# Start-up reordering in the two-layer kernel: DMA issue order on the sync queue, constant rows of the query stack, placement of GpSimd memsets, and warm-up length

A Trainium2 kernel in raw Bass, reviewed for correctness before it was run.

## The reference

~~~python
import numpy as np
import jax
import jax.numpy as jnp
def _softmax(x, axis=-1):
    return jax.nn.softmax(x, axis=axis)
def _gelu(x):
    return jax.nn.gelu(x, approximate=True)
def _silu(x):
    return jax.nn.silu(x)
def _sigmoid(x):
    return jax.nn.sigmoid(x)
def _layernorm(x, axis=-1, eps=1e-05):
    m = jnp.mean(x, axis=axis, keepdims=True)
    v = jnp.var(x, axis=axis, keepdims=True)
    return (x - m) / jnp.sqrt(v + eps)
def _scatter_add(tgt, idx, src, axis=0):
    return tgt.at[idx].add(src)
def _segment_sum(src, seg, n):
    return jax.ops.segment_sum(src, seg, n)
kernel_name = 'mk_seq_preln_d2_jaxref_r8_2a11ef'
def setup_inputs(seed: int=0):
    np.random.seed(seed)
    _w = jnp.asarray
    def _L0_attn_setup():
        import math
        import jax, jax.numpy as jnp
        import numpy as np
        NUM_HEAD = 16
        def get_slopes(n):
            def pow2(n):
                start = 2 ** (-2 ** (-(math.log2(n) - 3)))
                return [start * start ** i for i in range(n)]
            if math.log2(n).is_integer():
                return pow2(n)
            c = 2 ** math.floor(math.log2(n))
            return pow2(c) + get_slopes(2 * c)[0::2][:n - c]
        key = jax.random.key(seed)
        ks = jax.random.split(key, 9)
        B, T, C = (2, 256, 256)
        x = jax.random.normal(ks[0], (B, T, C), dtype=jnp.float32)
        std = 0.02
        Wq = std * jax.random.normal(ks[1], (C, C), dtype=jnp.float32)
        Wk = std * jax.random.normal(ks[2], (C, C), dtype=jnp.float32)
        Wv = std * jax.random.normal(ks[3], (C, C), dtype=jnp.float32)
        Wo = 0.02 / np.sqrt(2 * 24) * jax.random.normal(ks[4], (C, C), dtype=jnp.float32)
        bq = jnp.zeros((C,), jnp.float32)
        bk = jnp.zeros((C,), jnp.float32)
        bv = jnp.zeros((C,), jnp.float32)
        bo = jnp.zeros((C,), jnp.float32)
        return {'x': x, 'Wq': Wq, 'bq': bq, 'Wk': Wk, 'bk': bk, 'Wv': Wv, 'bv': bv, 'Wo': Wo, 'bo': bo}
    _L0_attn_in = _L0_attn_setup()
    def _L0_ffn_setup():
        import jax, jax.numpy as jnp
        import numpy as np
        DIM = 256
        HID = 704
        ZERO_POINT = 128.0
        def _qlinear(x, wq, scale):
            W = (wq.astype(jnp.float32) - ZERO_POINT) * scale[:, None]
            return jnp.einsum('bsd,hd->bsh', x, W)
        key = jax.random.key(seed)
        ks = jax.random.split(key, 7)
        B, S = (4, 256)
        sg = jax.random.uniform(ks[1], (HID,)) * (0.02 / np.sqrt(DIM)) + 0.0001
        su = jax.random.uniform(ks[3], (HID,)) * (0.02 / np.sqrt(DIM)) + 0.0001
        sd = jax.random.uniform(ks[5], (DIM,)) * (0.02 / np.sqrt(HID)) + 0.0001
        return {'x': jax.random.normal(ks[0], (B, S, DIM), dtype=jnp.float32), 'wq_gate': jax.random.randint(ks[2], (HID, DIM), 0, 32, dtype=jnp.int32), 's_gate': sg, 'wq_up': jax.random.randint(ks[4], (HID, DIM), 0, 32, dtype=jnp.int32), 's_up': su, 'wq_down': jax.random.randint(ks[6], (DIM, HID), 0, 32, dtype=jnp.int32), 's_down': sd}
    _L0_ffn_in = _L0_ffn_setup()
    def _L1_attn_setup():
        import jax, jax.numpy as jnp
        import numpy as np
        NH = 16
        key = jax.random.key(seed)
        ks = jax.random.split(key, 5)
        B, T, D = (2, 256, 256)
        scale = 0.02
        return {'x': jax.random.normal(ks[0], (B, T, D), dtype=jnp.float32), 'Wq': jax.random.normal(ks[1], (D, D), dtype=jnp.float32) * scale, 'Wk': jax.random.normal(ks[2], (D, D), dtype=jnp.float32) * scale, 'Wv': jax.random.normal(ks[3], (D, D), dtype=jnp.float32) * scale, 'Wo': jax.random.normal(ks[4], (D, D), dtype=jnp.float32) * scale}
    _L1_attn_in = _L1_attn_setup()
    def _L1_ffn_setup():
        import jax, jax.numpy as jnp
        import numpy as np
        B, S, H, I = (1, 64, 256, 768)
        def _quantized_matmul(x, w, scale):
            wq = w.astype(jnp.float8_e4m3fn).astype(x.dtype)
            y = jnp.einsum('bsi,io->bso', x, wq)
            return y * scale
        key = jax.random.key(seed)
        ks = jax.random.split(key, 7)
        return {'x': jax.random.normal(ks[0], (B, S, H), dtype=jnp.float32), 'gate_w': jax.random.normal(ks[1], (H, I), dtype=jnp.float32) * 0.02, 'up_w': jax.random.normal(ks[2], (H, I), dtype=jnp.float32) * 0.02, 'down_w': jax.random.normal(ks[3], (I, H), dtype=jnp.float32) * 0.02, 'gate_scale': jax.random.uniform(ks[4], (I,), dtype=jnp.float32, minval=0.5, maxval=1.5), 'up_scale': jax.random.uniform(ks[5], (I,), dtype=jnp.float32, minval=0.5, maxval=1.5), 'down_scale': jax.random.uniform(ks[6], (H,), dtype=jnp.float32, minval=0.5, maxval=1.5)}
    _L1_ffn_in = _L1_ffn_setup()
    _d = {'L0_attn_x': _L0_attn_in['x'], 'L0_attn_Wq': _L0_attn_in['Wq'], 'L0_attn_bq': _L0_attn_in['bq'], 'L0_attn_Wk': _L0_attn_in['Wk'], 'L0_attn_bk': _L0_attn_in['bk'], 'L0_attn_Wv': _L0_attn_in['Wv'], 'L0_attn_bv': _L0_attn_in['bv'], 'L0_attn_Wo': _L0_attn_in['Wo'], 'L0_attn_bo': _L0_attn_in['bo'], 'L0_ffn_wq_gate': _L0_ffn_in['wq_gate'], 'L0_ffn_s_gate': _L0_ffn_in['s_gate'], 'L0_ffn_wq_up': _L0_ffn_in['wq_up'], 'L0_ffn_s_up': _L0_ffn_in['s_up'], 'L0_ffn_wq_down': _L0_ffn_in['wq_down'], 'L0_ffn_s_down': _L0_ffn_in['s_down'], 'L1_attn_Wq': _L1_attn_in['Wq'], 'L1_attn_Wk': _L1_attn_in['Wk'], 'L1_attn_Wv': _L1_attn_in['Wv'], 'L1_attn_Wo': _L1_attn_in['Wo'], 'L1_ffn_gate_w': _L1_ffn_in['gate_w'], 'L1_ffn_up_w': _L1_ffn_in['up_w'], 'L1_ffn_down_w': _L1_ffn_in['down_w'], 'L1_ffn_gate_scale': _L1_ffn_in['gate_scale'], 'L1_ffn_up_scale': _L1_ffn_in['up_scale'], 'L1_ffn_down_scale': _L1_ffn_in['down_scale']}
    _x0 = _d['L0_attn_x']
    _d['L0_attn_x'] = jax.random.normal(jax.random.fold_in(jax.random.key(seed), 1), (1, 1024, 256), dtype=_x0.dtype)
    del _x0
    return _d
def reference(L0_attn_x, L0_attn_Wq, L0_attn_bq, L0_attn_Wk, L0_attn_bk, L0_attn_Wv, L0_attn_bv, L0_attn_Wo, L0_attn_bo, L0_ffn_wq_gate, L0_ffn_s_gate, L0_ffn_wq_up, L0_ffn_s_up, L0_ffn_wq_down, L0_ffn_s_down, L1_attn_Wq, L1_attn_Wk, L1_attn_Wv, L1_attn_Wo, L1_ffn_gate_w, L1_ffn_up_w, L1_ffn_down_w, L1_ffn_gate_scale, L1_ffn_up_scale, L1_ffn_down_scale):
    def _L0_attn_ref(x, Wq, bq, Wk, bk, Wv, bv, Wo, bo):
        import math
        import jax, jax.numpy as jnp
        import numpy as np
        NUM_HEAD = 16
        def get_slopes(n):
            def pow2(n):
                start = 2 ** (-2 ** (-(math.log2(n) - 3)))
                return [start * start ** i for i in range(n)]
            if math.log2(n).is_integer():
                return pow2(n)
            c = 2 ** math.floor(math.log2(n))
            return pow2(c) + get_slopes(2 * c)[0::2][:n - c]
        B, T, C = x.shape
        H = NUM_HEAD
        D = C // H
        slopes = jnp.asarray(get_slopes(H), dtype=jnp.float32)
        def split_heads(y):
            return y.reshape(B, T, H, D).transpose(0, 2, 1, 3)
        q = split_heads(x @ Wq + bq)
        k = split_heads(x @ Wk + bk)
        v = split_heads(x @ Wv + bv)
        attn = jnp.einsum('bhqd,bhkd->bhqk', q, k) / jnp.sqrt(jnp.float32(D))
        alibi = slopes[:, None, None] * (jnp.arange(T, dtype=jnp.float32) - (T - 1))[None, None, :]
        attn = attn + alibi
        causal = jnp.tril(jnp.ones((T, T), dtype=bool))[None, None]
        attn = jnp.where(causal, attn, jnp.finfo(jnp.float32).min)
        p = jax.nn.softmax(attn, axis=-1)
        o = jnp.einsum('bhqk,bhkd->bhqd', p, v).transpose(0, 2, 1, 3).reshape(B, T, C)
        return o @ Wo + bo
    def _L0_ffn_ref(x, wq_gate, s_gate, wq_up, s_up, wq_down, s_down):
        import jax, jax.numpy as jnp
        import numpy as np
        DIM = 256
        HID = 704
        ZERO_POINT = 128.0
        def _qlinear(x, wq, scale):
            W = (wq.astype(jnp.float32) - ZERO_POINT) * scale[:, None]
            return jnp.einsum('bsd,hd->bsh', x, W)
        gate = _qlinear(x, wq_gate, s_gate)
        gate = jax.nn.silu(gate)
        up = _qlinear(x, wq_up, s_up)
        return _qlinear(gate * up, wq_down, s_down)
    def _L1_attn_ref(x, Wq, Wk, Wv, Wo):
        import jax, jax.numpy as jnp
        import numpy as np
        NH = 16
        B, T, D = x.shape
        hd = D // NH
        q = (x @ Wq.T).reshape(B, T, NH, hd).transpose(0, 2, 1, 3)
        k = (x @ Wk.T).reshape(B, T, NH, hd).transpose(0, 2, 1, 3)
        v = (x @ Wv.T).reshape(B, T, NH, hd).transpose(0, 2, 1, 3)
        att = jnp.einsum('bhtd,bhsd->bhts', q, k) / jnp.sqrt(jnp.asarray(hd, x.dtype))
        neg = jnp.finfo(att.dtype).min
        mask = jnp.triu(jnp.full((T, T), neg, dtype=att.dtype), k=1)
        att = att + mask
        w = jax.nn.softmax(att, axis=-1)
        z = jnp.einsum('bhts,bhsd->bhtd', w, v)
        z = z.transpose(0, 2, 1, 3).reshape(B, T, D)
        return z @ Wo.T
    def _L1_ffn_ref(x, gate_w, up_w, down_w, gate_scale, up_scale, down_scale):
        import jax, jax.numpy as jnp
        import numpy as np
        B, S, H, I = (1, 64, 256, 768)
        def _quantized_matmul(x, w, scale):
            wq = w.astype(jnp.float8_e4m3fn).astype(x.dtype)
            y = jnp.einsum('bsi,io->bso', x, wq)
            return y * scale
        gate = jax.nn.silu(_quantized_matmul(x, gate_w, gate_scale))
        up = _quantized_matmul(x, up_w, up_scale)
        fuse = gate * up
        return _quantized_matmul(fuse, down_w, down_scale)
    x = L0_attn_x
    x = x + _L0_attn_ref(_layernorm(x, axis=-1), L0_attn_Wq, L0_attn_bq, L0_attn_Wk, L0_attn_bk, L0_attn_Wv, L0_attn_bv, L0_attn_Wo, L0_attn_bo)
    x = x + _L0_ffn_ref(_layernorm(x, axis=-1), L0_ffn_wq_gate, L0_ffn_s_gate, L0_ffn_wq_up, L0_ffn_s_up, L0_ffn_wq_down, L0_ffn_s_down)
    x = x + _L1_attn_ref(_layernorm(x, axis=-1), L1_attn_Wq, L1_attn_Wk, L1_attn_Wv, L1_attn_Wo)
    x = x + _L1_ffn_ref(_layernorm(x, axis=-1), L1_ffn_gate_w, L1_ffn_up_w, L1_ffn_down_w, L1_ffn_gate_scale, L1_ffn_up_scale, L1_ffn_down_scale)
    return x
_drawn_inputs = setup_inputs
def setup_inputs(seed=0):
    import zlib
    import numpy as np
    out = dict(_drawn_inputs(seed))
    spreads = {'L0_attn_bq': (0.0, 0.8),
     'L0_attn_bk': (0.0, 0.8),
     'L0_attn_bv': (0.0, 0.8),
     'L0_attn_bo': (0.0, 0.1)}
    factors = {'L0_attn_Wq': 8.0,
     'L0_attn_Wk': 8.0,
     'L0_attn_Wv': 8.0,
     'L0_attn_Wo': 8.0,
     'L0_ffn_s_gate': 8.0,
     'L0_ffn_s_up': 8.0,
     'L0_ffn_s_down': 8.0,
     'L1_attn_Wq': 8.0,
     'L1_attn_Wk': 8.0,
     'L1_attn_Wv': 4.018,
     'L1_attn_Wo': 4.317,
     'L1_ffn_gate_scale': 5.343,
     'L1_ffn_up_scale': 6.178,
     'L1_ffn_down_scale': 5.998}
    for name, (base, spread) in spreads.items():
        noise = np.random.default_rng([zlib.crc32(name.encode()), seed]).standard_normal(out[name].shape)
        drawn = base * np.exp(spread * noise) if base else spread * noise
        out[name] = jnp.asarray(drawn.astype(out[name].dtype))
    for name, factor in factors.items():
        out[name] = (out[name] * factor).astype(out[name].dtype)
    return out
~~~

## The kernel before

This version passed the check below.

Parts that the change does not touch are left out, as marked.

~~~python
from contextlib import ExitStack
import numpy as np
import concourse.bass as bass
from concourse import mybir
P = 128
T, C = 1024, 256
NH, HD = 16, 16
HID0, HID1 = 704, 768
NT = T // P
CH = 512
NC = T // CH
CJ = C // P
G = 4
NG = NH // G
TPC = CH // P
LAYERS = 2
HT = 6
STRIP = 32
NEG = -3.0e38
EPS = 1e-5
COL_BV = 0
COL_S0 = COL_BV + CJ
COL_SD0 = COL_S0 + 2 * HT
COL_S1 = COL_SD0 + CJ
N_COLS = COL_S1 + 2 * HT
ZERO_POINT = 128.0
SCALE = float(HD) ** -0.5
F32, BF16, FP16, I32 = mybir.dt.float32, mybir.dt.bfloat16, mybir.dt.float16, mybir.dt.int32
ALU = mybir.AluOpType
ACT = mybir.ActivationFunctionType
AX_X = mybir.AxisListType.X
Q_PARTS = (0, 0, 0, 1, 1, 2)
K_PARTS = (2, 0, 1, 0, 1, 0)
QK_ROWS = len(Q_PARTS) * HD
ALIBI_ROWS = (3, 0)
MAX_ROWS = 2
X_PIECES = (slice(0, 2), slice(2, TPC), slice(TPC, NT))
TAIL_GAP = 32
K_MAX = [QK_ROWS + a for a in ALIBI_ROWS]
K_EXP = [k + MAX_ROWS for k in K_MAX]
def qk_job(n):
    return n // 2 % CJ, n // (2 * CJ), n % 2
N_QK = CJ * NC * 2
def hid_rows(layer, ht):
    return min(P, (HID0, HID1)[layer] - ht * P)
def ring_a_jobs():
    jobs = []
    for L in range(LAYERS):
        if L == 0:
            jobs.append(("bqk_cols",))
        jobs += [("xnT", L, t) for t in range(TPC)]
        jobs += [("xnT", L, t) for t in range(TPC, NT)]
        if L == 0:
            jobs.append(("cols",))
        jobs += [("v", L, t) for t in range(NT)]
        if L == 0:
            jobs += [(w, k) for w in ("gateT", "upT", "downT") for k in range(HT // 2)]
            jobs += [("w1T", m) for m in range(4)]
        jobs += [("onT", L, t) for t in range(NT)]
        gates = [("gate", L, c, ht) for c in range(NC) for ht in range(HT)]
        turns = [("ffnT", L, t) for t in range(NT)] if L == 0 else []
        jobs += turns[0:TPC] + gates[0:1] + turns[TPC:] + gates[1:]
    return jobs
def ring_b_jobs():
    jobs = []
    for L in range(LAYERS):
        jobs += [("qk", L, n) for n in range(N_QK)]
        if L == 0:
            jobs.append(("bias",))
        for t in range(NT + 2):
            if t < NT:
                jobs.append(("on", L, t))
            if t >= 2:
                jobs.append(("wo", L, t - 2))
        ups = [("up", L, c, ht) for c in range(NC) for ht in range(HT)]
        turns = [("ffnT", L, t) for t in range(NT)] if L == 1 else []
        jobs += turns[0:TPC] + ups[0:1] + turns[TPC:] + ups[1:]
        jobs += [("down", L, t) for t in range(NT)]
    return jobs
A_AT = {job: n for n, job in enumerate(ring_a_jobs())}
B_AT = {job: n for n, job in enumerate(ring_b_jobs())}
def max_items(c):
    items = []
    if c > 0:
        items += [(qt, 0, (h,), 0, CH * c) for qt in range(TPC) for h in range(G)]
    for qt in reversed(range(TPC)):
        keys = P * (qt + 1)
        per = CH // keys
        items += [(qt, 1, tuple(range(h, h + per)), CH * c, keys) for h in range(0, G, per)]
    return items
CGS = [(0, 0), (1, 0), (2, 0), (0, 1), (1, 1), (2, 1), (3, 1), (3, 0)]
N_CG = len(CGS)
M_BANKS = 3
T_LAG = 2
TURN_AHEAD = 5
FIRST_HALF_AFTER = 5
QK_FIRST = 2
WARM = 60
COLS_BEFORE = 4
V_FIRST = (5, 2)
FIRST_TURN_AHEAD = 7
FFN0_AFTER = 2
W1_AFTER = 4
FIRST_MAX_BEFORE = 6
PV_LAG = 1
W8_DOWN_AT = 3
def attention_order():
    entries = []
    waiting = []
    for cg in range(N_CG):
        for n, it in enumerate(max_items(CGS[cg][1])):
            entries.append(("max", cg, it))
            if waiting and n == T_LAG:
                entries.append(("turn", waiting.pop()))
        waiting.append(cg)
    entries.append(("turn", waiting.pop()))
    order, done = [], 0
    def upto(n):
        nonlocal done
        while done < min(n, len(entries)):
            order.append(entries[done])
            done += 1
    turned = {e[1]: n + 1 for n, e in enumerate(entries) if e[0] == "turn"}
    def wide(s):
        cg, kt = exp_steps()[s]
        return (CH - max(kt * P - CGS[cg][1] * CH, 0)) / CH
    at, needed = 0.0, []
    for s, (cg, kt) in enumerate(exp_steps()):
        if kt == 0:
            needed.append((at, turned[cg] + (TURN_AHEAD if cg else FIRST_TURN_AHEAD)))
        at += wide(s)
    def pace(w):
        here = max(y for x, y in needed if x <= w)
        for x0, y0 in needed:
            for x1, y1 in needed:
                if x0 <= w < x1:
                    here = max(here, y0 + (y1 - y0) * (w - x0) / (x1 - x0))
        return int(here)
    at = 0.0
# ... lines 140 to 142 left out
        upto(pace(at + 0.25 * wide(s)))
        order.append(("exp", s, 1))
        upto(pace(at + 0.5 * wide(s)))
        if s >= PV_LAG:
            order.append(("pv", s - PV_LAG))
        at += wide(s)
    upto(len(entries))
    for s in range(len(exp_steps()) - PV_LAG, len(exp_steps())):
        order.append(("pv", s))
    return order
def exp_steps():
    return [(cg, kt) for cg in range(N_CG) for kt in range(TPC * (CGS[cg][1] + 1))]
STEPS = exp_steps()
ORDER = attention_order()
N_MAX = sum(e[0] in ("max", "turn") for e in ORDER)
LAST_STEP = {cg: max(s for s, x in enumerate(STEPS) if x[0] == cg) for cg in range(N_CG)}
def step_span(s):
    cg, kt = STEPS[s]
    g, c = CGS[cg]
    return g, c, kt, max(kt * P - c * CH, 0), kt * P >= c * CH
STEEP = [h for h in range(NH) if (P - 1) * 2.0 ** (-0.5 * (h + 1)) > 80.0]
TRI = [s for s in range(len(STEPS)) if step_span(s)[4]]
TRI_AT = {s: n for n, s in enumerate(TRI)}
N_TRI = len(TRI)
def alibi_tail():
    bf16 = mybir.dt.np(BF16)
    start = 2.0 ** -0.5
    slopes = np.array([start * start ** i for i in range(NH)], np.float32)
    bias = slopes[:, None] * (np.arange(T, dtype=np.float32) - np.float32(T - 1))[None, :]
    rest = bias.astype(np.float32) / np.float32(SCALE)
    rows = []
    for _ in range(3):
        part = rest.astype(bf16)
        rows.append(part)
        rest = rest - part.astype(np.float32)
    rows += [np.ones((NH, T), bf16)] * (MAX_ROWS + ALIBI_ROWS[0])
    apart = np.zeros((len(rows), NH * NC, CH + TAIL_GAP), bf16)
    apart[:, :, 0:CH] = np.stack(rows).reshape(len(rows), NH * NC, CH)
    return apart
def two_layer_kernel(nc, a, out, tail):
    with ExitStack() as ctx:
        def sb(name, shape, dt):
            return ctx.enter_context(nc.sbuf_tensor(name, shape, dt))
        def sem(name):
            return ctx.enter_context(nc.semaphore(name))
        ps = ctx.enter_context(nc.psum_tensor("ps", [P, 8, CH], F32))
        x = sb("x", [P, NT, C], F32)
        xn = sb("xn", [P, NT, C], F32)
        xnT = sb("xnT", [P, CJ, T], F32)
        xhl = xnT[:, :, :].bitcast(FP16).rearrange("p j (s t) -> p j s t", s=2)
        parts = sb("parts", [P, 4, 3, CH], BF16)
        rest = sb("rest", [P, 2, CH], F32)
        qS = sb("qS", [P, NC, NH, CH], BF16)
        kS = sb("kS", [P, NH, T], BF16)
        v1 = sb("v1", [P, NT, NH, 2 * HD], F32)
        prob = sb("prob", [P, 3, G, CH], F32)
        oT = sb("oT", [P, NG, T], F32)
        onT = sb("onT", [P, 2, CJ, P], F32)
        rec = sb("rec", [P, 2, NH], F32)
        mx = sb("mx", [P, 2, TPC, G, 2], F32)
        mm = sb("mm", [P, 2, TPC * G], F32)
        mneg = sb("mneg", [P, 2, 2, G, TPC], BF16)
        mT = sb("mT", [2 * G * TPC, 2, P], BF16)
        w0 = sb("w0", [P, 4, CJ, C], F32)
        w1r = oT[:, :, :].rearrange("p g t -> p (g t)")[:, 0:4 * CJ * C].rearrange(
            "p (m j i) -> p m j i", m=4, j=CJ)
        w1T = sb("w1T", [P, 4, CJ, C], F32)
        bqk_rows = sb("bqk_rows", [2 * CJ, P], F32)
        bqk = sb("bqk", [P, 2, CJ], F32)
        col_rows = sb("col_rows", [N_COLS, P], F32)
        cols = sb("cols", [P, N_COLS], F32)
        bv = cols[:, COL_BV:COL_BV + CJ]
        s0 = cols[:, COL_S0:COL_S0 + 2 * HT].rearrange("p (m k) -> p m k", m=2)
        sd0 = cols[:, COL_SD0:COL_SD0 + CJ]
        s1 = cols[:, COL_S1:COL_S1 + 2 * HT].rearrange("p (m k) -> p m k", m=2)
        bo = sb("bo", [P, C], F32)
        flat = prob[:, :, :, :].rearrange("p r g q -> p (r g q)")
        after_lead = 2 * HT * C + CJ * HID0
        slot_words = 3 * CH // 2
        in_xn = xn[:, :, :].rearrange("p t i -> p (t i)")
        def half_words(words):
            return words.bitcast(BF16).rearrange("p (r q) -> p r q", r=3)
        part_slots = [parts[:, n] for n in range(4)]
        part_slots += [half_words(flat[:, after_lead + n * slot_words:after_lead + (n + 1) * slot_words]) for n in range(2)]
        part_slots += [half_words(in_xn[:, n * slot_words:(n + 1) * slot_words]) for n in range(2)]
        g0 = flat[:, 0:2 * HT * C].rearrange("p (m k i) -> p m k i", m=2, k=HT)
        d0 = flat[:, 2 * HT * C:2 * HT * C + CJ * HID0].rearrange("p (j i) -> p j i", j=CJ)
        gu0T = sb("gu0T", [P, 2, CJ, HID0], F32)
        d0T = sb("d0T", [P, HT, C], F32)
        w8 = oT[:, :, :].rearrange("p g t -> p (g t)")[:, 0:CJ * HID1]
        w8m = oT[:, :, :].rearrange("p g t -> p (g t)")[:, CJ * HID1:2 * CJ * HID1]
        w8_down = [parts[:, 2 * n:2 * n + 2].rearrange("p n r q -> p (n r q)").bitcast(F32) for n in range(2)]
        gu1 = sb("gu1", [P, 2, CJ, HID1], FP16)
        w0p = gu1[:, :, :, :].rearrange("p m j i -> p (m j i)").bitcast(F32)[:, 0:2 * CJ * C].rearrange(
            "p (m j i) -> p m j i", m=2, j=CJ)
        d1 = w0[:, :, :, :].rearrange("p m j i -> p (m j i)").bitcast(BF16)[:, 0:HT * C].rearrange("p (k i) -> p k i", k=HT)
        sd1 = sb("sd1", [P, C], F32)
        stats = sb("stats", [P, NT, 6], F32)
        mv = sb("mv", [P, NT, 2], F32)
        ve = sb("ve", [P, NT], F32)
        rstd = sb("rstd", [P, NT], F32)
        nhalf = sb("nhalf", [P, NT], F32)
        warm = sb("warm", [P, 1], F32)
        ident = sb("ident", [P, P], F32)
        identb = sb("identb", [P, P], BF16)
        mask_q = sb("mask_q", [P, P], BF16)
        mask_k = sb("mask_k", [P, P], BF16)
        q_flat = qS[:, :, :, :].rearrange("p c h t -> p (c h t)")
        q_chunks = q_flat.rearrange("p (n t) -> p n t", t=CH)
        k_chunks = kS[:, :, :].rearrange("p h t -> p (h t)").rearrange("p (n t) -> p n t", t=CH)
        fT = q_flat.bitcast(F32)[:, 0:HT * T].rearrange("p (k t) -> p k t", k=HT)
        f3 = [q_flat[:, n * HT * T:(n + 1) * HT * T].rearrange("p (k t) -> p k t", k=HT) for n in range(2)] + [kS[:, 0:HT]]
        f_whole, f_rest = prob[:, :, 0], prob[:, :, 1]
        y = prob[:, :, 2, 0:C]
        sg = rest
        bqk_dims = rest[0:2 * CJ, 0, 0:P]
        x_in = [sem(f"x_in{n}") for n in range(len(X_PIECES))]
        w0_in, wvo_in = [sem(f"w0_in{m}") for m in range(2)], sem("wvo_in")
        w0_turned, bqk_turned = sem("w0_turned"), sem("bqk_turned")
        b0_in, bo_in = sem("b0_in"), sem("bo_in")
        rows_zero, rows_in = sem("rows_zero"), sem("rows_in")
        w1_in = sem("w1_in")
        ffn0_in, ffn0d_in = sem("ffn0_in"), sem("ffn0d_in")
        ffn1s_in = sem("ffn1s_in")
        w8_in = sem("w8_in")
        tail_in = sem("tail_in")
        a_full, a_free = sem("a_full"), sem("a_free")
        b_full, b_free = sem("b_full"), sem("b_free")
        s_full, s_free = sem("s_full"), sem("s_free")
        m_full, m_free = sem("m_full"), sem("m_free")
        tri_done = sem("tri_done")
        ones_v = sem("ones_v")
        pv_done, o_taken = sem("pv_done"), sem("o_taken")
        consts, consts_step = sem("consts"), sem("consts_step")
        stats_done, rstd_done, xn_done = sem("stats_done"), sem("rstd_done"), sem("xn_done")
        rstd_step = sem("rstd_step")
        dve_step = sem("dve_step")
        hi_done, mid_done, lo_done = sem("hi_done"), sem("mid_done"), sem("lo_done")
        stacked = [sem(f"stacked{n}") for n in range(N_QK)]
        mneg_done, mT_done = sem("mneg_done"), sem("mT_done")
        m_stacked = [sem(f"m_stacked{k}") for k in range(2)]
        ones_k = sem("ones_k")
        ffn0_w = sem("ffn0_w")
        w8_exp, w8_round = sem("w8_exp"), sem("w8_round")
        bo_done = sem("bo_done")
        x_biased = sem("x_biased")
        f_done = sem("f_done")
        fx_hi = sem("fx_hi")
        f_hi, f_left, f_mid, f_lo = sem("f_hi"), sem("f_left"), sem("f_mid"), sem("f_lo")
        y_done = sem("y_done")
        x_final = sem("x_final")
        stored = sem("stored")
        ctx.enter_context(nc.allow_non_contiguous_dma(reason="biases and scales, a few elements per partition"))
        block = ctx.enter_context(nc.Block())
        N_STEP = len(STEPS)
        def attn_w(L, m):
            if L == 0:
                return w0p[:, m] if m < 2 else w0[:, m]
            return w1T[:, m]
        def by_dim(row):
            return row.rearrange("p (m h d) -> p m d h", m=CJ, d=HD)
        def dim_first(row):
            return row.rearrange("p (m d h) -> p m d h", m=CJ, d=HD)
        @block.sync
        def _(sp):
            xin = a["L0_attn_x"].rearrange("o (t p) c -> p (o t) c", p=P)
            for piece, tiles in zip(x_in, X_PIECES):
                sp.dma_start(x[:, tiles, :], xin[:, tiles, :]).then_inc(piece, 16)
            for m, n in ((2, "Wv"), (3, "Wo")):
                sp.dma_start(w0[:, m], a[f"L0_attn_{n}"].rearrange("(j p) o -> p j o", p=P)).then_inc(wvo_in, 16)
            full = HID0 // P
            sp.dma_start(k_chunks[QK_ROWS:K_EXP[0]], tail[0:ALIBI_ROWS[0] + MAX_ROWS, :, 0:CH]).then_inc(tail_in, 16)
            sp.dma_start(q_chunks[QK_ROWS:K_MAX[0]], tail[ALIBI_ROWS[0] + MAX_ROWS:, :, 0:CH]).then_inc(tail_in, 16)
            sp.wait_ge(rows_zero, 1)
            for m, n in enumerate(("gate", "up")):
                s, row = a[f"L0_ffn_s_{n}"], COL_S0 + m * HT
                sp.dma_start(col_rows[row:row + full], s[0:full * P].rearrange("(k p) -> k p", p=P)).then_inc(rows_in, 16)
                sp.dma_start(col_rows[row + full:row + HT, 0:HID0 - full * P], s[full * P:HID0].unsqueeze(0)).then_inc(rows_in, 16)
            for row, n in ((COL_SD0, "L0_ffn_s_down"), (COL_BV, "L0_attn_bv"),
                           (COL_S1, "L1_ffn_gate_scale"), (COL_S1 + HT, "L1_ffn_up_scale")):
                whole = a[n].rearrange("(k p) -> k p", p=P)
                sp.dma_start(col_rows[row:row + whole.shape[0]], whole).then_inc(rows_in, 16)
            sp.dma_start(bo[:], a["L0_attn_bo"].unsqueeze(0).to_broadcast([P, C])).then_inc(bo_in, 16)
            def spread(L, k):
                mt, c, w = qk_job(k)
                heads = slice(mt * NH // CJ, (mt + 1) * NH // CJ)
                for part, done in enumerate((hi_done, mid_done, lo_done)):
                    sp.wait_ge(done, L * N_QK + k + 1)
                    for r, stands in enumerate((Q_PARTS, K_PARTS)[w]):
                        if stands == part:
                            rows = slice(r, QK_ROWS, len(Q_PARTS))
                            dst = qS[rows, c, heads, :] if w == 0 else kS[rows, heads, c * CH:(c + 1) * CH]
                            sp.dma_start(dst, part_slots[k][:, part]).then_inc(stacked[k], 16)
            def spread_max(L, cg):
                g, c = CGS[cg]
                sp.wait_ge(mT_done, L * N_CG + cg + 1)
                sp.dma_start(qS[K_MAX[L]:K_EXP[L], c, g * G:(g + 1) * G, :], mT[:, cg % 2, :]).then_inc(m_stacked[cg % 2], 16)
            for L in range(LAYERS):
                for k in range(N_QK):
                    if (L, k) == (0, FFN0_AFTER):
                        for m, n in enumerate(("gate", "up")):
                            w = a[f"L0_ffn_wq_{n}"]
                            sp.dma_start(g0[:, m, 0:full].bitcast(I32), w[0:full * P].rearrange("(k p) i -> p k i", p=P)).then_inc(ffn0_in, 16)
                            sp.dma_start(g0[0:HID0 - full * P, m, full].bitcast(I32), w[full * P:HID0]).then_inc(ffn0_in, 16)
                    if (L, k) == (0, W1_AFTER):
                        sp.dma_start(d0[:, :, :].bitcast(I32), a["L0_ffn_wq_down"].rearrange("(j p) i -> p j i", p=P)).then_inc(ffn0d_in, 16)
                        for m, n in enumerate(("Wq", "Wk", "Wv", "Wo")):
                            sp.dma_start(w1r[:, m], a[f"L1_attn_{n}"].rearrange("(j p) i -> p j i", p=P)).then_inc(w1_in, 16)
                    if k == FIRST_MAX_BEFORE:
                        spread_max(L, 0)
                    spread(L, k)
                for cg in range(1, N_CG):
                    spread_max(L, cg)
                if L == 0:
                    sp.wait_ge(pv_done, N_STEP)
                    sp.dma_start(k_chunks[K_MAX[1]:K_EXP[1]], tail[ALIBI_ROWS[0]:ALIBI_ROWS[0] + MAX_ROWS, :, 0:CH]).then_inc(ones_k, 16)
            yout = out.rearrange("o (t p) c -> p (o t) c", p=P)
            for t in range(NT):
                sp.wait_ge(x_final, t + 1)
                sp.dma_start(yout[:, t, :], x[:, t, :]).then_inc(stored, 16)
            sp.wait_ge(stored, 16 * NT)
        @block.gpsimd
        def _(pool):
            k = [0]
            def chain(ins):
                ins.then_inc(consts_step, 1)
                k[0] += 1
                pool.wait_ge(consts_step, k[0])
            nc.gpsimd.memset(nhalf[:], -0.5)
            nc.gpsimd.memset(ident[:], 0.0)
            nc.gpsimd.memset(identb[:], 0.0)
            nc.gpsimd.memset(mask_q[:], 0.0)
            chain(nc.gpsimd.memset(mask_k[:], 0.0))
            for m in (ident, identb):
                nc.gpsimd.affine_select(out=m[:], in_=m[:], compare_op=ALU.not_equal, fill=1.0, base=0,
                                        pattern=[[-1, P]], channel_multiplier=1)
            nc.gpsimd.affine_select(out=mask_q[:], in_=mask_q[:], compare_op=ALU.is_ge, fill=NEG, base=0,
                                    pattern=[[-1, P]], channel_multiplier=1)
            nc.gpsimd.affine_select(out=mask_k[:], in_=mask_k[:], compare_op=ALU.is_ge, fill=NEG, base=0,
                                    pattern=[[1, P]], channel_multiplier=-1).then_inc(consts, 1)
            nc.gpsimd.memset(v1[:, :, :, HD:2 * HD], 1.0).then_inc(ones_v, 1)
            def round_columns(w, top, dst, cols):
                chain(nc.gpsimd.tensor_scalar(top[:, cols], top[:, cols], 2.0 ** -6, 1.5 * 2.0 ** 20, ALU.max, ALU.mult))
                chain(nc.gpsimd.tensor_tensor(w[:, cols], w[:, cols], top[:, cols], ALU.add))
                chain(nc.gpsimd.tensor_tensor(w[:, cols], w[:, cols], top[:, cols], ALU.subtract))
                chain(nc.gpsimd.tensor_scalar(top[:, cols], w[:, cols], 0.55 * 2.0 ** 120, 0.0, ALU.mult, ALU.mult))
                return nc.gpsimd.tensor_tensor(dst[:, cols], w[:, cols], top[:, cols], ALU.add)
            def round_down(quarter):
                if quarter == 0:
                    pool.wait_ge(w8_exp, 3)
                wide = HT * C // NG
                ins = round_columns(w8_down[0], w8_down[1], d1[:, :, :].rearrange("p k i -> p (k i)"),
                                    slice(quarter * wide, (quarter + 1) * wide))
                if quarter == NG - 1:
                    ins.then_inc(w8_round, 1)
            def cut_triangles(L):
                for s in TRI:
                    g, c, kt, off, _ = step_span(s)
                    if L == 1 and c == NC - 1 and off == 0:
                        round_down(g)
                    n = L * N_STEP + s
                    for pair in range(G // 2):
                        pool.wait_ge(s_free, 2 * n + pair + 1)
                        square = prob[:, n % 3, 2 * pair:2 * pair + 2, off:off + P]
                        nc.gpsimd.affine_select(out=square, in_=square, compare_op=ALU.is_ge, fill=0.0, base=0,
                                                pattern=[[0, 2], [1, P]], channel_multiplier=-1).then_inc(tri_done, 1)
            def rstd_of(n):
                for pair in range(2 * n, 2 * n + 2):
                    tiles = slice(2 * (pair % 4), 2 * (pair % 4) + 2)
                    pool.wait_ge(stats_done, pair + 1)
                    nc.gpsimd.tensor_scalar(ve[:, tiles], mv[:, tiles, 1], EPS, None, ALU.add).then_inc(rstd_step, 1)
                    pool.wait_ge(rstd_step, pair + 1)
                    nc.gpsimd.tensor_tensor(rstd[:, tiles], ve[:, tiles], nhalf[:, tiles], ALU.pow).then_inc(rstd_done, 1)
            rstd_of(0)
            rstd_of(1)
            pool.wait_ge(rstd_done, 4)
            pool.wait_ge(ffn0_in, 16 * 4)
            pool.wait_ge(a_free, A_AT[("cols",)] + 1)
            for m in range(2):
                for ht in range(HT):
                    r = hid_rows(0, ht)
                    w = g0[0:r, m, ht]
                    if m * HT + ht and (r < P or ht == 0):
                        pool.wait_ge(ffn0_w, m * HT + ht)
                    nc.gpsimd.tensor_scalar(w, w.bitcast(I32), -ZERO_POINT, s0[0:r, m, ht:ht + 1], ALU.add, ALU.mult).then_inc(ffn0_w, 1)
            pool.wait_ge(ffn0_w, 2 * HT)
            pool.wait_ge(ffn0d_in, 16)
            for j in range(CJ):
                nc.gpsimd.tensor_scalar(d0[:, j], d0[:, j].bitcast(I32), -ZERO_POINT, sd0[:, j:j + 1], ALU.add, ALU.mult).then_inc(ffn0_w, 1)
            pool.dma_start(sd1[:], a["L1_ffn_down_scale"].unsqueeze(0).to_broadcast([P, C])).then_inc(ffn1s_in, 16)
            pool.wait_ge(xn_done, NT)
            pool.wait_ge(bo_done, 1)
            for t in range(NT):
                nc.gpsimd.tensor_tensor(x[:, t], x[:, t], bo[:], ALU.add).then_inc(x_biased, 1)
            cut_triangles(0)
            rstd_of(2)
            rstd_of(3)
            pool.wait_ge(ffn1s_in, 16)
            pool.wait_ge(b_full, B_AT["wo", 0, NT - 1] + 1)
            w8_src = [a["L1_ffn_gate_w"].rearrange("(j p) i -> p j i", p=P),
                      a["L1_ffn_up_w"].rearrange("(j p) i -> p j i", p=P),
                      a["L1_ffn_down_w"].rearrange("(k p) i -> p k i", p=P)]
            for n in range(2):
                if n:
                    pool.wait_ge(w8_round, n)
                pool.dma_start(w8.rearrange("p (j i) -> p j i", j=w8_src[n].shape[1]), w8_src[n]).then_inc(w8_in, 16)
                pool.wait_ge(w8_exp, n + 1)
                dst = gu1[:, n].rearrange("p j i -> p (j i)")
                round_columns(w8, w8m, dst, slice(0, CJ * HID1)).then_inc(w8_round, 1)
            rstd_of(4)
            rstd_of(5)
            for n in range(4):
# ... lines 455 to 459 left out
            for n in range(NC * HT):
                span = slice(n // HT * CH, (n // HT + 1) * CH)
                pool.wait_ge(f_left, n + 1)
                pool.wait_ge(f_mid, n + 1)
                nc.gpsimd.tensor_tensor(f3[2][:, n % HT, span], f_rest[:, n % 3], f3[1][:, n % HT, span], ALU.subtract).then_inc(f_lo, 1)
        @block.tensor
        def _(pe):
# ... lines 467 to 525 left out
            def max_scores(L, n, cg, item):
# ... lines 527 to 529 left out
                for i, h in enumerate(heads):
                    span = bank[:, i * keys:(i + 1) * keys]
                    for r in range(0, P, STRIP):
                        seen = keys if part == 0 or r == P - 2 * STRIP else keys - P + r + STRIP
                        mmi = nc.tensor.matmul(span[r:r + STRIP, 0:seen], qS[0:K_MAX[L], c, g * G + h, qt * P + r:qt * P + r + STRIP],
                                               kS[0:K_MAX[L], g * G + h, key0:key0 + seen], start=True, stop=part == 0)
                    if part == 1:
                        for r in range(0, P, STRIP):
# ... lines 538 to 544 left out
            def exp_scores(L, s, pair):
# ... lines 546 to 549 left out
                for i in range(2):
# ... lines 551 to 553 left out
                    for r in range(0, P, STRIP):
                        mmi = nc.tensor.matmul(bank[r:r + STRIP, off:CH], kS[0:K_EXP[L], h, kt * P + r:kt * P + r + STRIP],
                                               qS[0:K_EXP[L], c, h, off:CH], start=True, stop=not masked)
                    if masked:
                        for r in range(0, P, STRIP):
# ... lines 559 to 561 left out
            def times_v(L, s):
# ... lines 563 to 572 left out
                for h in range(G):
                    mmi = nc.tensor.matmul(bank[32 * h:32 * h + 32, off:CH], v1[:, kt, g * G + h, :],
                                           prob[:, n % 3, h, off:CH], start=kt == 0, stop=s == LAST_STEP[cg])
                mmi.then_inc(pv_done, 1)
            def attention(L):
# ... lines 578 to 581 left out
                for n_entry, entry in enumerate(ORDER):
                    if entry[0] == "max":
                        _, cg, item = entry
                        g, c = CGS[cg]
                        for n in range(N_QK):
                            mt, nc_, _w = qk_job(n)
                            if mt == g * CJ // NG and nc_ <= c and n not in ready:
# ... lines 589 to 686 left out
                nc.tensor.transpose(bank[:, 0:N_COLS], col_rows[:], ident[0:N_COLS, 0:N_COLS]).then_inc(a_full, 1)
            pe.wait_ge(consts, 1)
            turn_bqk()
            for _n in range(WARM):
                nc.tensor.matmul(ps[:, 7, 0:P], identb[:], mask_q[:], start=True, stop=True)
            for L in range(LAYERS):
                ln_transposes("xnT", 2 * L, 0, L, take_a, a_full)
                for n in range(N_QK):
                    if (L, n) in ((0, 0), (0, 1)):
                        pe.wait_ge(w0_turned, (n + 1) * CJ)
                    if n == QK_FIRST:
                        ln_transposes("xnT", 2 * L, 1, L, take_a, a_full)
                    if (L, n) == (0, COLS_BEFORE):
                        turn_cols()
                        pe.wait_ge(wvo_in, 16 * 2)
                    mt, c, w = qk_job(n)
                    bank = take_b(("qk", L, n))
                    pe.wait_ge(a_free, A_AT["xnT", L, (c + 1) * TPC - 1] + 1)
                    for j in range(CJ):
                        mmi = nc.tensor.matmul(bank[:, :], attn_w(L, w)[:, j, mt * P:(mt + 1) * P],
                                               xnT[:, j, c * CH:(c + 1) * CH], start=j == 0, stop=j == CJ - 1)
                    mmi.then_inc(b_full, 1)
                    if L == 0 and n >= N_QK // 2:
                        side_job(L, n - N_QK // 2)
                if L == 0:
                    bank = take_b(("bias",))
                    pe.wait_ge(a_free, A_AT[("cols",)] + 1)
                    for j in range(CJ):
                        mmi = nc.tensor.matmul(bank[:, 0:C], bv[:, j:j + 1].to_broadcast([P, P]), w0[:, 3, j, :],
                                               start=j == 0, stop=j == CJ - 1)
                    mmi.then_inc(b_full, 1)
                for side in range(N_QK // 2 if L == 0 else 0, V_FIRST[L]):
                    side_job(L, side)
                if L == 0:
                    pe.wait_ge(ones_v, 1)
                    pe.wait_ge(tail_in, 16 * 2)
                else:
                    pe.wait_ge(ones_k, 16)
                attention(L)
                out_projection(L)
                ffn(L)
        @block.scalar
        def _(act):
            for m, n in enumerate(("bq", "bk")):
                act.dma_start(bqk_rows[m * CJ:(m + 1) * CJ], a[f"L0_attn_{n}"].rearrange("(j p) -> j p", p=P)).then_inc(b0_in, 16)
            for m, n in enumerate(("Wq", "Wk")):
                act.dma_start(w0[:, m], a[f"L0_attn_{n}"].rearrange("(j p) o -> p j o", p=P)).then_inc(w0_in[m], 16)
            def bank_a(job):
                n = A_AT[job]
                act.wait_ge(a_full, n + 1)
                return ps[:, n % 4]
            def drain_transposed(job, L, tiles=range(NT)):
                for t in tiles:
                    bank = bank_a((job, L, t))
                    nc.scalar.copy(xnT[:, :, t * P:(t + 1) * P], bank[:, 0:C].rearrange("p (j t) -> p j t", j=CJ)).then_inc(a_free, 1)
            def qk_parts(L):
                def middle(m):
                    act.wait_ge(b_free, B_AT["qk", L, m] + 1)
                    nc.scalar.copy(part_slots[m][:, 1], rest[:, m % 2]).then_inc(mid_done, 1)
                for n in range(N_QK + 1):
                    if n == QK_FIRST:
                        middle(n - 1)
                        drain_transposed("xnT", L, range(TPC, NT))
                    if (L, n) == (0, COLS_BEFORE):
                        bank = bank_a(("cols",))
                        nc.scalar.copy(cols[:], bank[:, 0:N_COLS]).then_inc(a_free, 1)
                    if n < N_QK:
                        mt, _, w = qk_job(n)
                        job = B_AT["qk", L, n]
                        act.wait_ge(b_full, job + 1)
                        if L:
# ... lines 758 to 762 left out
            def turn_w0(m):
                act.wait_ge(w0_in[m], 16)
                for j in range(CJ):
                    nc.scalar.copy(dim_first(w0p[:, m, j]), by_dim(w0[:, m, j])).then_inc(w0_turned, 1)
            act.wait_ge(b0_in, 16 * 2)
            nc.scalar.copy(bqk_dims.rearrange("r (d h) -> r d h", d=HD), bqk_rows[:, :].rearrange("r (h d) -> r d h", d=HD)).then_inc(bqk_turned, 1)
            bank = bank_a(("bqk_cols",))
            nc.scalar.copy(bqk[:, :, :].rearrange("p w j -> p (w j)"), bank[:, 0:2 * CJ]).then_inc(a_free, 1)
            turn_w0(0)
            for L in range(LAYERS):
# ... lines 773 to 777 left out
                if L == 0:
                    act.wait_ge(ones_v, 1)
                for t in range(NT):
                    bank = bank_a(("v", L, t))
                    nc.scalar.copy(v1[:, t, :, 0:HD], bank[:, 0:C].rearrange("p (h d) -> p h d", h=NH)).then_inc(a_free, 1)
                if L == 0:
                    for m, name in enumerate(("gateT", "upT")):
# ... lines 785 to 877 left out
        def _(dve):
# ... lines 879 to 958 left out
            for L in range(LAYERS):
                if L == 0:
                    ln_normalise(0, 1)
                    dve.wait_ge(a_free, A_AT[("bqk_cols",)] + 1)
                for n in range(N_QK + 1):
                    if n < N_QK:
                        mt, _, w = qk_job(n)
                        bank = bank_b(("qk", L, n))
                        dve.wait_ge(hi_done, L * N_QK + n + 1)
                        if L * N_QK + n >= 2:
                            dve.wait_ge(lo_done, L * N_QK + n - 1)
                        bias = bqk[:, w, mt:mt + 1] if L == 0 else 0.0
                        nc.vector.scalar_tensor_tensor(rest[:, n % 2], bank, bias, part_slots[n][:, 0],
                                                       ALU.add, ALU.subtract).then_inc(b_free, 1)
                    if n >= 1:
                        m = n - 1
                        dve.wait_ge(mid_done, L * N_QK + m + 1)
                        nc.vector.tensor_tensor(part_slots[m][:, 2], rest[:, m % 2], part_slots[m][:, 1], ALU.subtract).then_inc(lo_done, 1)
                if L == 0:
# ... lines 978 to 985 left out
                for t in range(NT + 2):
                    if t < NT:
                        bank = bank_b(("on", L, t)).rearrange("p (h d) -> p h d", h=NH)
                        chain(nc.vector.reciprocal(rec[:, t % 2].unsqueeze(2), bank[:, :, HD:HD + 1]))
                        settle()
                        nc.vector.tensor_tensor(xn[:, t].rearrange("p (h d) -> p h d", h=NH), bank[:, :, 0:HD],
                                                rec[:, t % 2].unsqueeze(2).to_broadcast([P, NH, HD]), ALU.mult).then_inc(b_free, 1)
                    if t >= 2:
                        add_to_x("wo", L, t - 2).then_inc(b_free, 1)
# ... lines 995 to 1056 left out
_INS = ["L0_attn_x", "L0_attn_Wq", "L0_attn_bq", "L0_attn_Wk", "L0_attn_bk", "L0_attn_Wv", "L0_attn_bv", "L0_attn_Wo",
# ... lines 1058 to 1060 left out
def kernel(**inputs):
# ... lines 1062 to 1065 left out
    for name in _INS:
        arr = np.ascontiguousarray(inputs[name])
        arrays[f"in_{name}"] = arr
        aps[name] = nc.dram_tensor(f"in_{name}", arr.shape, mybir.dt.from_np(arr.dtype), kind="ExternalInput").ap()
    arrays["alibi_tail"] = alibi_tail()
    tail = nc.dram_tensor("alibi_tail", arrays["alibi_tail"].shape, BF16, kind="ExternalInput").ap()
    out = nc.dram_tensor("out", (1, T, C), F32, kind="ExternalOutput").ap()
    two_layer_kernel(nc, aps, out, tail)
    r = run_bass_kernel_spmd(nc, [arrays], core_ids=[0])
    return r.results[0]["out"]
~~~

## The change

The change shortens the start of layer 0. The three rows of ones in the query stack are no longer loaded from DRAM. GpSimd writes them with one memset through an fp32 view whose word is two bf16 ones, and the `v1` ones move behind the first layer-norm scales. On the sync queue the small scale rows now go ahead of `Wv`, `Wo` and the ALiBi tail, the first max spread of layer 0 follows all eight query/key spreads, and fewer warm-up matmuls run.

~~~diff
--- before.py
+++ after.py
@@ -24,8 +24,9 @@
 COL_S1 = COL_SD0 + CJ
 N_COLS = COL_S1 + 2 * HT
 ZERO_POINT = 128.0
 SCALE = float(HD) ** -0.5
+TWO_ONES = float(np.array([0x3F803F80], np.uint32).view(np.float32)[0])
 F32, BF16, FP16, I32 = mybir.dt.float32, mybir.dt.bfloat16, mybir.dt.float16, mybir.dt.int32
 ALU = mybir.AluOpType
 ACT = mybir.ActivationFunctionType
 AX_X = mybir.AxisListType.X
@@ -94,15 +95,15 @@
 T_LAG = 2
 TURN_AHEAD = 5
 FIRST_HALF_AFTER = 5
 QK_FIRST = 2
-WARM = 60
+WARM = 26
 COLS_BEFORE = 4
 V_FIRST = (5, 2)
 FIRST_TURN_AHEAD = 7
 FFN0_AFTER = 2
 W1_AFTER = 4
-FIRST_MAX_BEFORE = 6
+FIRST_MAX_BEFORE = (N_QK, 6)
 PV_LAG = 1
 W8_DOWN_AT = 3
 def attention_order():
     entries = []
@@ -174,9 +175,9 @@
     for _ in range(3):
         part = rest.astype(bf16)
         rows.append(part)
         rest = rest - part.astype(np.float32)
-    rows += [np.ones((NH, T), bf16)] * (MAX_ROWS + ALIBI_ROWS[0])
+    rows += [np.ones((NH, T), bf16)] * MAX_ROWS
     apart = np.zeros((len(rows), NH * NC, CH + TAIL_GAP), bf16)
     apart[:, :, 0:CH] = np.stack(rows).reshape(len(rows), NH * NC, CH)
     return apart
 def two_layer_kernel(nc, a, out, tail):
@@ -247,9 +248,8 @@
         identb = sb("identb", [P, P], BF16)
         mask_q = sb("mask_q", [P, P], BF16)
         mask_k = sb("mask_k", [P, P], BF16)
         q_flat = qS[:, :, :, :].rearrange("p c h t -> p (c h t)")
-        q_chunks = q_flat.rearrange("p (n t) -> p n t", t=CH)
         k_chunks = kS[:, :, :].rearrange("p h t -> p (h t)").rearrange("p (n t) -> p n t", t=CH)
         fT = q_flat.bitcast(F32)[:, 0:HT * T].rearrange("p (k t) -> p k t", k=HT)
         f3 = [q_flat[:, n * HT * T:(n + 1) * HT * T].rearrange("p (k t) -> p k t", k=HT) for n in range(2)] + [kS[:, 0:HT]]
         f_whole, f_rest = prob[:, :, 0], prob[:, :, 1]
@@ -270,9 +270,9 @@
         b_full, b_free = sem("b_full"), sem("b_free")
         s_full, s_free = sem("s_full"), sem("s_free")
         m_full, m_free = sem("m_full"), sem("m_free")
         tri_done = sem("tri_done")
-        ones_v = sem("ones_v")
+        ones_v, ones_q = sem("ones_v"), sem("ones_q")
         pv_done, o_taken = sem("pv_done"), sem("o_taken")
         consts, consts_step = sem("consts"), sem("consts_step")
         stats_done, rstd_done, xn_done = sem("stats_done"), sem("rstd_done"), sem("xn_done")
         rstd_step = sem("rstd_step")
@@ -307,13 +307,9 @@
         def _(sp):
             xin = a["L0_attn_x"].rearrange("o (t p) c -> p (o t) c", p=P)
             for piece, tiles in zip(x_in, X_PIECES):
                 sp.dma_start(x[:, tiles, :], xin[:, tiles, :]).then_inc(piece, 16)
-            for m, n in ((2, "Wv"), (3, "Wo")):
-                sp.dma_start(w0[:, m], a[f"L0_attn_{n}"].rearrange("(j p) o -> p j o", p=P)).then_inc(wvo_in, 16)
             full = HID0 // P
-            sp.dma_start(k_chunks[QK_ROWS:K_EXP[0]], tail[0:ALIBI_ROWS[0] + MAX_ROWS, :, 0:CH]).then_inc(tail_in, 16)
-            sp.dma_start(q_chunks[QK_ROWS:K_MAX[0]], tail[ALIBI_ROWS[0] + MAX_ROWS:, :, 0:CH]).then_inc(tail_in, 16)
             sp.wait_ge(rows_zero, 1)
             for m, n in enumerate(("gate", "up")):
                 s, row = a[f"L0_ffn_s_{n}"], COL_S0 + m * HT
                 sp.dma_start(col_rows[row:row + full], s[0:full * P].rearrange("(k p) -> k p", p=P)).then_inc(rows_in, 16)
@@ -321,8 +317,11 @@
             for row, n in ((COL_SD0, "L0_ffn_s_down"), (COL_BV, "L0_attn_bv"),
                            (COL_S1, "L1_ffn_gate_scale"), (COL_S1 + HT, "L1_ffn_up_scale")):
                 whole = a[n].rearrange("(k p) -> k p", p=P)
                 sp.dma_start(col_rows[row:row + whole.shape[0]], whole).then_inc(rows_in, 16)
+            for m, n in ((2, "Wv"), (3, "Wo")):
+                sp.dma_start(w0[:, m], a[f"L0_attn_{n}"].rearrange("(j p) o -> p j o", p=P)).then_inc(wvo_in, 16)
+            sp.dma_start(k_chunks[QK_ROWS:K_EXP[0]], tail[:, :, 0:CH]).then_inc(tail_in, 16)
             sp.dma_start(bo[:], a["L0_attn_bo"].unsqueeze(0).to_broadcast([P, C])).then_inc(bo_in, 16)
             def spread(L, k):
                 mt, c, w = qk_job(k)
                 heads = slice(mt * NH // CJ, (mt + 1) * NH // CJ)
@@ -337,9 +336,9 @@
                 g, c = CGS[cg]
                 sp.wait_ge(mT_done, L * N_CG + cg + 1)
                 sp.dma_start(qS[K_MAX[L]:K_EXP[L], c, g * G:(g + 1) * G, :], mT[:, cg % 2, :]).then_inc(m_stacked[cg % 2], 16)
             for L in range(LAYERS):
-                for k in range(N_QK):
+                for k in range(N_QK + 1):
                     if (L, k) == (0, FFN0_AFTER):
                         for m, n in enumerate(("gate", "up")):
                             w = a[f"L0_ffn_wq_{n}"]
                             sp.dma_start(g0[:, m, 0:full].bitcast(I32), w[0:full * P].rearrange("(k p) i -> p k i", p=P)).then_inc(ffn0_in, 16)
@@ -347,11 +346,12 @@
                     if (L, k) == (0, W1_AFTER):
                         sp.dma_start(d0[:, :, :].bitcast(I32), a["L0_ffn_wq_down"].rearrange("(j p) i -> p j i", p=P)).then_inc(ffn0d_in, 16)
                         for m, n in enumerate(("Wq", "Wk", "Wv", "Wo")):
                             sp.dma_start(w1r[:, m], a[f"L1_attn_{n}"].rearrange("(j p) i -> p j i", p=P)).then_inc(w1_in, 16)
-                    if k == FIRST_MAX_BEFORE:
+                    if k == FIRST_MAX_BEFORE[L]:
                         spread_max(L, 0)
-                    spread(L, k)
+                    if k < N_QK:
+                        spread(L, k)
                 for cg in range(1, N_CG):
                     spread_max(L, cg)
                 if L == 0:
                     sp.wait_ge(pv_done, N_STEP)
@@ -379,9 +379,8 @@
             nc.gpsimd.affine_select(out=mask_q[:], in_=mask_q[:], compare_op=ALU.is_ge, fill=NEG, base=0,
                                     pattern=[[-1, P]], channel_multiplier=1)
             nc.gpsimd.affine_select(out=mask_k[:], in_=mask_k[:], compare_op=ALU.is_ge, fill=NEG, base=0,
                                     pattern=[[1, P]], channel_multiplier=-1).then_inc(consts, 1)
-            nc.gpsimd.memset(v1[:, :, :, HD:2 * HD], 1.0).then_inc(ones_v, 1)
             def round_columns(w, top, dst, cols):
                 chain(nc.gpsimd.tensor_scalar(top[:, cols], top[:, cols], 2.0 ** -6, 1.5 * 2.0 ** 20, ALU.max, ALU.mult))
                 chain(nc.gpsimd.tensor_tensor(w[:, cols], w[:, cols], top[:, cols], ALU.add))
                 chain(nc.gpsimd.tensor_tensor(w[:, cols], w[:, cols], top[:, cols], ALU.subtract))
@@ -415,8 +414,10 @@
                     nc.gpsimd.tensor_tensor(rstd[:, tiles], ve[:, tiles], nhalf[:, tiles], ALU.pow).then_inc(rstd_done, 1)
             rstd_of(0)
             rstd_of(1)
             pool.wait_ge(rstd_done, 4)
+            nc.gpsimd.memset(q_flat[QK_ROWS:K_MAX[0]].bitcast(F32), TWO_ONES).then_inc(ones_q, 1)
+            nc.gpsimd.memset(v1[:, :, :, HD:2 * HD], 1.0).then_inc(ones_v, 1)
             pool.wait_ge(ffn0_in, 16 * 4)
             pool.wait_ge(a_free, A_AT[("cols",)] + 1)
             for m in range(2):
                 for ht in range(HT):
@@ -718,9 +719,10 @@
                 for side in range(N_QK // 2 if L == 0 else 0, V_FIRST[L]):
                     side_job(L, side)
                 if L == 0:
                     pe.wait_ge(ones_v, 1)
-                    pe.wait_ge(tail_in, 16 * 2)
+                    pe.wait_ge(tail_in, 16)
+                    pe.wait_ge(ones_q, 1)
                 else:
                     pe.wait_ge(ones_k, 16)
                 attention(L)
                 out_projection(L)
~~~

## The check

The check is the build for the chip, then a run in the instruction-level simulator with its race detector on. The run must end, and the outputs must be finite and agree with the reference within bounds. The ways it can end:

A. it passes
B. a data race: two accesses to the same memory (SBUF, PSUM or DRAM) that nothing orders, a PSUM bank conflict among them
C. a semaphore race: a wait that different increments can meet, or an increment or clear that is not ordered with a wait and can change what the wait sees
D. deadlock or hang: instructions wait on each other for ever, whether the build finds the cycle, the simulator stops, or the run times out
E. NaN or inf turns up in an output or on the way
F. wrong values: finite, but they differ from the reference by more than the check allows
G. a read of memory that was never written or still holds another tile's data, or an access out of bounds
H. the build refuses the kernel: no space, an operand or instruction that the hardware rules do not allow, or a check of the builder such as low-precision accumulation
I. the chip stops the program with an error

## The review, before the run

**Ones rows of `qS` (most changed, least trusted).**
- `QK_ROWS` is 6·16 = 96, `K_MAX` is [99, 96] and `K_EXP` is [101, 98]. The memset `q_flat[QK_ROWS:K_MAX[0]].bitcast(F32)` covers partitions 96 to 98 and all 16384 bf16 columns, which is 8192 fp32 words. That is exactly the region the removed DMA filled.
- `TWO_ONES` is 0x3F803F80 = 1 + 127/65536, exact in a Python float and in fp32, so both halves read back as bf16 1.0. The start partition is 96 and the row length is even. `fT` already takes the same fp32 view of `q_flat`.
- Other writers of `qS` in layer 0: `spread` writes rows 0 to 95, and `spread_max` writes 99:101. All are disjoint from 96:99.
- The readers are `max_scores` (99 rows) and `exp_scores` (101 rows), both inside `attention(0)`. They run after `pe.wait_ge(ones_q, 1)`, and the memset increments `ones_q` once.
- Later writers include `fT` in the layer-0 FFN and `spread_max` in layer 1 (rows 96:98). Both follow PE work that itself follows the wait, through `m_full`/`mT_done` or the ring semaphores.

**Tail.**
- `alibi_tail` now has 3 + `MAX_ROWS` = 5 rows, and `k_chunks[96:101]` takes 5. Layer 1 still reads `tail[3:5]`, which are the ones.
- There is one DMA, so `tail_in` reaches 16, and the PE wait was lowered to 16. The layer-1 rewrite of `kS` rows 96:98 waits `pv_done` at `N_STEP`, which follows the PE's wait on `tail_in`.

**`ones_v` moved.**
- ACT waits for it before it drains `v`, and PE waits before attention.
- Pool now reaches it after `rstd_of(0)`, `rstd_of(1)` and `rstd_done` ≥ 4. Those need four `stats_done` increments, which come from DVE statistics on the input `x`. Nothing there needs a drained `v` bank, so no cycle forms.
- Both memsets precede `ffn0_in` and the `cols` wait, so neither can hold them up. Pool's `chain` counter is untouched, because this memset never used it.

**Sync queue order.**
- `Wv`, `Wo` and the tail now sit behind `rows_zero`. None of the visible Pool or ACT code raises that semaphore. It belongs to the zeroing of `col_rows`, which needs no weights.
- `rows_in` still gets 2+2+4 = 8 DMAs. `wvo_in` still gets 32, and PE waits for 32 at `COLS_BEFORE`, before any `v` or bias matmul.
- The `bo` load keeps its own semaphore, `bo_in`.

**`FIRST_MAX_BEFORE = (N_QK, 6)`.**
- `N_QK` = 8 and the loop runs k = 0..8. Layer 0 issues `spread_max(0, 0)` at k = 8, and layer 1 keeps 6. `if k < N_QK` guards the extra trip, and neither `FFN0_AFTER` nor `W1_AFTER` matches it. Each layer therefore issues cg 0 exactly once.
- The possible cycle is `spread(0, 7)` waiting for `hi_done`, `mid_done` and `lo_done` at 8. Those come from the QK loops on ACT and DVE, fed by PE matmuls that all precede `attention(0)`. None of them waits on `m_stacked`, so only time is lost.
- `mT` is double-buffered by `cg % 2`. A later first read only delays its reuse.

**WARM 26.** The warm matmuls write bank 7, nobody reads the result, and the next writer is also PE. They wait on `consts`.

**Build and names.** `N_QK` and `np` exist before their uses. The visible uses of `q_chunks` are gone. One more semaphore stays below the 256 on the core, of which some are reserved. The Trainium skill page on SBUF asks for element-aligned starts, and the fp32 view meets that.

**Numerics.** The attention operands hold the same values as before.

**Remaining doubt.** The omitted lines could still use `q_chunks`, `tail_in` at 32 or an integer `FIRST_MAX_BEFORE`. The omitted DVE prologue that should raise `rows_zero` cannot be read either. The place that deserves the least trust is the memset handover of `qS` rows 96:99.

Chances: A 92%, B 2%, C 1%, D 2%, E 0.5%, F 1%, G 0.5%, H 1%, I 0%.

Forecast: A

## The result

The version failed with a data race.

~~~text
RaceCondition: Serialization hazard (Pool instruction with Q7 core 0 writing SBUF partitions 96-111 then Pool instruction with Q7 core 6 writing SBUF partitions 96-111): the earlier instruction is Pool instruction #23 and engine Pool is only synchronized with Pool instructions through #22 when the current instruction issues; two Q7 cores both reading, or both writing, the same 16 SBUF partitions at the same time can corrupt data and hang the Pool engine (seen on trn2 hardware). Make the Pool engine wait for the earlier instruction's completion before it issues the current one.
Earlier instruction:
I-309 :  PL Memset wait:S[rstd_done]>=4 out=[dt.float32@qS_set+786432:[[8192, 3], [1, 8192]]] mode=Const constant=1065369472  update:S[ones_q]++1
Current instruction:
I-310 :  PL Memset out=[dt.float32@v1_set+16:[[4096, 128], [32, 128], [1, 16]]] mode=Const constant=1065353216  update:S[ones_v]++1
~~~

## The repair

A later version passed the same check. Against the failing version:

~~~diff
--- before.py
+++ after.py
@@ -409,20 +409,22 @@
                 for pair in range(2 * n, 2 * n + 2):
                     tiles = slice(2 * (pair % 4), 2 * (pair % 4) + 2)
                     pool.wait_ge(stats_done, pair + 1)
                     nc.gpsimd.tensor_scalar(ve[:, tiles], mv[:, tiles, 1], EPS, None, ALU.add).then_inc(rstd_step, 1)
                     pool.wait_ge(rstd_step, pair + 1)
                     nc.gpsimd.tensor_tensor(rstd[:, tiles], ve[:, tiles], nhalf[:, tiles], ALU.pow).then_inc(rstd_done, 1)
             rstd_of(0)
             rstd_of(1)
             pool.wait_ge(rstd_done, 4)
+            nc.gpsimd.memset(v1[:, :, :, HD:2 * HD], 1.0).then_inc(ones_v, 1)
+            pool.wait_ge(ones_v, 1)
             nc.gpsimd.memset(q_flat[QK_ROWS:K_MAX[0]].bitcast(F32), TWO_ONES).then_inc(ones_q, 1)
-            nc.gpsimd.memset(v1[:, :, :, HD:2 * HD], 1.0).then_inc(ones_v, 1)
+            pool.wait_ge(ones_q, 1)
             pool.wait_ge(ffn0_in, 16 * 4)
             pool.wait_ge(a_free, A_AT[("cols",)] + 1)
             for m in range(2):
                 for ht in range(HT):
                     r = hid_rows(0, ht)
                     w = g0[0:r, m, ht]
                     if m * HT + ht and (r < P or ht == 0):
                         pool.wait_ge(ffn0_w, m * HT + ht)
                     nc.gpsimd.tensor_scalar(w, w.bitcast(I32), -ZERO_POINT, s0[0:r, m, ht:ht + 1], ALU.add, ALU.mult).then_inc(ffn0_w, 1)
~~~

## Why

**Fault.** These two adjacent Pool lines cause it:

- `nc.gpsimd.memset(q_flat[QK_ROWS:K_MAX[0]].bitcast(F32), TWO_ONES).then_inc(ones_q, 1)`
- `nc.gpsimd.memset(v1[:, :, :, HD:2 * HD], 1.0).then_inc(ones_v, 1)`

Pool waits for nothing between them.

The tool text identifies both. I-309 has `[[8192, 3], [1, 8192]]` at offset 786432 = 96 · 8192, so it covers partitions 96 to 98. Its constant 1065369472 is 0x3F803F80, the word of `TWO_ONES`. I-310 has `[[4096, 128], [32, 128], [1, 16]]`, the ones of `v1` on all 128 partitions.

The bytes do not overlap: one memset writes `qS` and the other `v1`. What collides is the 16-partition group 96-111. The tool has Q7 core 0 write that group in the three-partition memset and Q7 core 6 write it in the 128-partition one. This fits cores being assigned from the instruction's own first partition, so that a write starting at 96 begins on core 0. That rule is inferred from the message, and by itself it does not explain the waits around the 64-row `tensor_scalar` in the dequantising loop, which starts at partition 0, so the number of partitions may matter too.

**Order of events.**
1. `pool.wait_ge(rstd_done, 4)` holds back I-309. The tool counts Pool as synchronised only through #22.
2. I-309 issues as #23, and core 0 starts writing 8192 words in each of three rows.
3. I-310 carries no wait. Core 6 has no part in I-309 and may start on its share of `v1` at once.
4. Cores 0 and 6 may then both write partitions 96-111. The increment of `ones_q` does not help, because only the PE waits for it.

In the version before, Pool had no such three-partition write. The ones of `qS` came by DMA, and the `v1` memset followed an `affine_select` that also covers all 128 partitions.

**Repair.** The repaired order is `v1` memset, `pool.wait_ge(ones_v, 1)`, `qS` memset, `pool.wait_ge(ones_q, 1)`.

- The wait on `ones_v` removes the reported pair in the new order. Pool issues the narrow memset only once the wide one has completed.
- The wait on `ones_q` guards the other side. The next Pool write is `tensor_scalar` on `g0[0:r, m, ht]` with r = 128. The waits before it are on `ffn0_in` (DMA) and on `a_free` for `cols` (ACT), and neither depends on the narrow memset. Without this wait the same hazard should appear there; that variant was not run.
- Swapping the memsets should not by itself be a cure (not run). Keeping the old order with one `pool.wait_ge(ones_q, 1)` between the two should also do, since the wide memset is then followed by another 128-partition write (not run).

The waits are a real cure. They make Pool wait for completion, which is what the message asks for.

The repair leaves alone `WARM`, the sync queue order, `FIRST_MAX_BEFORE`, the shorter `tail` and the `TWO_ONES` value, and the repaired version passed. Those parts are therefore not at fault.

**Not settled.** The run stopped at the first hazard, so it does not show whether the failing version had others. No run tests each new wait alone.

## On a chip

It may well fail there: the tool message says two Q7 cores writing the same 16 partitions at once can corrupt data and hang the Pool engine, and that this was seen on trn2 hardware. The Trainium skill's GPSIMD Engine Reference supports the premise that consecutive Pool instructions are no barrier between the cores, but it describes stale reads rather than two writers. It also gives core k partitions 16k to 16k+15 of every instruction, and under that mapping core 6 would do both writes, so the collision rests on the tool message. Nothing shown runs this kernel on a chip.

## The review in hindsight

The review forecast A and gave B 2%. It named the `qS` memset as the place of least trust, but only for its handover to other engines.

What went wrong is a missing step. "All are disjoint from 96:99" is right for `spread` and `spread_max` in layer 0, which are DMAs, but the search stopped at writers of that tensor. "Pool's `chain` counter is untouched, because this memset never used it" is right too, but the review did not go on to ask whether Pool should wait for the memset. The case of two Pool instructions in program order on different tensors was not considered. The `ones_v` paragraph checked the new position for its readers' waits and for cycles, not against the Pool instruction just before it.

The code gave a hint before any run. In the dequantising loop, `if m * HT + ht and (r < P or ht == 0):` makes Pool wait before each 64-row `tensor_scalar` and before the full-height one that follows in the next `m`. `pool.wait_ge(ffn0_w, 2 * HT)` closes the last case. The slices there do not overlap either, so the waits follow the change in partition count. The new three-row memset changes the partition range from 128 rows to 96:99 and back, without a wait after it.

## What to carry to other kernels

When a Pool instruction on a partial partition range is added or moved, check the Pool instructions before and after it, as far as the nearest Pool wait that orders them, even where they touch different tensors. Two Q7 cores can meet in one group of 16 partitions although no byte is shared, and program order on Pool does not separate them. An increment that only another engine waits for does not by itself order Pool against itself.
